# A change to a kernel

A Trainium2 kernel in raw Bass. Each change is traced through the code before it is run; then its result is given, and at the end why.

## The inputs

From the reference program:

~~~python
kernel_name = 'mk_gnn_resnorm_d4_gnn_r16_92e58b'
~~~

The reference program's inputs, by name, type and shape:

~~~text
x: float32 [12500, 64]
src: int32 [400000]
dst: int32 [400000]
edge_type_2: int32 [400000]
edge_weight: float32 [400000]
edge_weight_n2: float32 [400000]
L0_gnn_relation_emb: float32 [2, 64]
L0_gnn_att_w: float32 [128, 1]
L0_gnn_att_b: float32 [1]
L0_gnn_W_w: float32 [64, 64]
L0_gnn_W_b: float32 [64]
L1_gnn_W: float32 [64, 64]
L1_gnn_b: float32 [64]
~~~

## The kernel

This version passes the check below. Parts that the changes do not touch are left out, as marked.

~~~python
import concourse.bass as bass
from concourse import mybir
from concourse.alu_op_type import AluOpType as ALU
from contextlib import ExitStack
F32, I32, I16, BF16 = mybir.dt.float32, mybir.dt.int32, mybir.dt.int16, mybir.dt.bfloat16
ACT = mybir.ActivationFunctionType
AX = mybir.AxisListType
ds = bass.ds
P = 128
N, F, E = 12500, 64, 400000
C = E // P
GC = 5
NG = C // GC
Q = 125
CQ = C // Q
HQ = CQ // GC
GE = GC * P
T = (N + P - 1) // P
# ... lines 19 to 23 left out
KEYS = 2 * NP
ROWS = KEYS + P
# ... lines 26 to 96 stand in the diff
    return 16 * sum(GC if G00 + m < G0 else 1 for m in range(n % 2, n + 1, 2))
SLICES = [(0, 32), (32, 64), (64, 84), (84, T)]
ZONES = [(0, 25), (25, 50), (50, 74), (74, T)]
def program(nc, x, src, dst, edge_type_2, edge_weight, edge_weight_n2, rel, att_w, att_b, W0, b0, W1, b1, out):
    ctx = ExitStack()
    with ctx:
        def sb(name, shape, dt=F32):
            return ctx.enter_context(nc.sbuf_tensor(name, shape, dt))
        def sem(name):
            return ctx.enter_context(nc.semaphore(name))
        tables = [nc.dram_tensor(f"table{k}", (ROWS, F), F32, kind="Internal").ap() for k in range(NTAB)]
        xt = [nc.dram_tensor(f"xt{l}", (NP, F), F32, kind="Internal").ap() for l in range(3)]
# ... lines 109 to 114 left out
        w_d = nc.dram_tensor("w_d", (2, P, C), F32, kind="Internal").ap()
        src_i = sb("src_i", [P, C], I32)
        dst_l = sb("dst_l", [P, C])
# ... lines 118 to 124 stand in the diff
        key_f = arena[:, 0:C]
        same = arena[:, 3125:3765].bitcast(BF16)
        oh = arena[:, 3765:4085].bitcast(BF16)
# ... lines 128 to 130 left out
        blk0 = arena[:, 6005:6005 + BR * DT // 2].bitcast(BF16)
        lo0 = arena[:, 8455:8455 + BR * P].bitcast(BF16)
        at_sb = [arena[:, 9735 + p * 512:9735 + (p + 1) * 512] for p in range(2)]
        xb = [arena[:, 10759 + p * P:10759 + (p + 1) * P] for p in range(2)]
        xw = [arena[0:WD, 11015 + p * GC * F:11015 + (p + 1) * GC * F] for p in range(2)]
# ... lines 136 to 142 left out
        OW = GC * WD
        ohr = arena[:, 1950:1950 + OHR * OW]
# ... lines 145 to 167 left out
        iota_f = sb("iota_f", [P, P])
# ... lines 169 to 183 left out
        stat = sb("stat", [P, 3 * T])
# ... lines 185 to 189 left out
        wlim = sb("wlim", [Q, 1])
        epsc = sb("epsc", [P, 1])
        raw = [acc[0:Q, k * CQ * P:(k + 1) * CQ * P] for k in range(3)] + \
              [y[0:Q, k * CQ * P:(k + 1) * CQ * P] for k in range(2)]
        r_dst, r_src, r_key, r_w, r_w2 = raw
        key16 = acc[0:Q, 3 * CQ * P:3 * CQ * P + CQ * P // 2].bitcast(I16)
# ... lines 196 to 214 stand in the diff
        BK = 512
        ps_bt = ps[0:WD, 0:GE]
        ps_m = ps[:, 2 * BK:2 * BK + GC * F]
        ps_pair = [ps[:, (3 + 2 * p) * BK:(5 + 2 * p) * BK] for p in range(2)]
        ps_tr0 = [ps[:, (3 + p) * BK:(4 + p) * BK] for p in range(2)]
# ... lines 220 to 226 stand in the diff
        ps_B = [ps[:, (2 + p) * BK:(2 + p) * BK + BT_ * F] for p in range(2)]
        ps_O = [ps[:, (6 - p) * BK:(6 - p) * BK + BT_ * (F + 1)] for p in range(2)]
        const_done, ld_dst, ld_st, ld_w, ld_c, ld_x, xpad = (sem(n) for n in (
            "const_done", "ld_dst", "ld_st", "ld_w", "ld_c", "ld_x", "xpad"))
        key16_done, keyrow_w, list_done, tr_done, dch, zeros_done = (sem(n) for n in (
            "key16_done", "keyrow_w", "list_done", "tr_done", "dch", "zeros_done"))
        ev = [sem("ev_dve"), sem("ev_act")]
        wt_ps, wt_done = sem("wt_ps"), sem("wt_done")
        keyb_in = [sem(f"keyb_in{p}") for p in range(2)]
        xw_in = [sem(f"xw_in{p}") for p in range(2)]
        xb_in = [sem(f"xb_in{p}") for p in range(2)]
        same_done, bt_done, bts_done, m_done, msg_done, idx_done, rep_done = (sem(n) for n in (
            "same_done", "bt_done", "bts_done", "m_done", "msg_done", "idx_done", "rep_done"))
        scat = [sem(f"scat{k}") for k in range(NTAB)]
        blk0_done, lo0_done, lo0_step, blk0_sum, d0_add = (sem(n) for n in (
            "blk0_done", "lo0_done", "lo0_step", "blk0_sum", "d0_add"))
        at_ps, at_done, s_sum, s_add, cleared0, codes_done, xb_zero = (sem(n) for n in (
            "at_ps", "at_done", "s_sum", "s_add", "win_cleared", "codes_done", "xb_zero"))
        w_saved, w_back, win_zero = (sem(n) for n in ("w_saved", "w_back", "win_zero"))
# ... lines 246 to 249 left out
        cmin_done, cmin_w, cmin_l, base_done, base_w, base_l, rows_done = (sem(n) for n in (
            "cmin_done", "cmin_w", "cmin_l", "base_done", "base_w", "base_l", "rows_done"))
        bad_done, bad_w, nb_done, nb_w, nq_w, nq_l, tot_done = (sem(n) for n in (
            "bad_done", "bad_w", "nb_done", "nb_w", "nq_w", "nq_l", "tot_done"))
        passed = sem("passed")
        sum_done, e0, e0x, att_c, att_z = (sem(n) for n in ("sum_done", "e0", "e0x", "att_c", "att_z"))
        gath = [sem(f"gath{p}") for p in range(R)]
        blk_done, lo_done, blk_sum, d_add = ([sem(f"{n}{l}") for l in range(3)] for n in
                                             ("blk_done", "lo_done", "blk_sum", "d_add"))
# ... lines 259 to 264 stand in the diff
        f0_free, f0_row, f0_ld, f0_x, f0_same, f0_mm, f0_msg, f0_s = (sem(n) for n in (
            "f0_free", "f0_row", "f0_ld", "f0_x", "f0_same", "f0_mm", "f0_msg", "f0_s"))
        main_end, o_done, o_used = ([sem(f"{n}{l}") for l in range(3)] for n in ("main_end", "o_done", "o_used"))
        yl_done = sem("yl_done")
        ln, sq_done, sd_done, var_done, cen_done, x_new, x_out = (sem(n) for n in (
            "ln", "sq_done", "sd_done", "var_done", "cen_done", "x_new", "x_out"))
        block = ctx.enter_context(nc.Block())
        def wait_alone(eng, sem_, value):
            eng.wait_ge(sem_, value)
            if not isinstance(value, int):
                eng.sem_inc(passed, 1)
# ... lines 276 to 286 stand in the diff
                self.r = [eng.alloc_register(f"{nm}{k}") for k in range(4)]
                self.n = eng.alloc_register(f"{nm}_n")
# ... lines 289 to 294 left out
            def next(self):
                self.eng.reg_add(self.n, self.n, 1)
                return self.eng.snap(self.n, min_val=1, max_val=3 * C)
        x3 = xs[:, :].rearrange("p (j f) -> p j f", f=XW)
        def bc(ap, n, m):
            return ap.unsqueeze(2).to_broadcast([ap.shape[0], n, m])
# ... lines 301 to 315 left out
        win_x = win.rearrange("p (x s) -> p s x", s=T)
        @block.sync
        def _(sp):
# ... lines 319 to 338 left out
            sp.dma_start(x3[0:LAST, T - 1, 0:F], x[(T - 1) * P:N, :]).then_inc(ld_x, 16)
            sp.wait_ge(keyrow_w, 16)
            sp.wait_ge(rows_done, 1)
# ... lines 342 to 350 stand in the diff
                             key_rows[g:g + 1, :].to_broadcast([P, GE])).then_inc(keyb_in[n % 2], 16)
                if n >= 2:
                    sp.wait_ge(m_done, n - 1)
# ... lines 354 to 360 stand in the diff
                    for k, w in enumerate((w1_c, w12_c)):
                        sp.wait_ge(ev[0], evacuated(4 * per_list)[0])
                        sp.wait_ge(ev[1], evacuated(4 * per_list)[1])
                        sp.dma_start(w_d[k, :, :], w).then_inc(w_saved, 16)
# ... lines 365 to 404 left out
            for k in range(NTAB):
                sp.wait_ge(scat[k], landed(NT0 * GC)[k])
            sp.wait_ge(s_add, NU * NS0)
            sp.wait_ge(cleared0, NS0 * NU // UZ)
            for b in range(NB):
                if b >= 2:
                    sp.wait_ge(sum_done, b - 1)
                for k in range(NTAB):
                    sp.dma_start(stage[b % 2][:, k * BN:(k + 1) * BN].rearrange("p (j f) -> p j f", f=2 * F),
# ... lines 414 to 421 stand in the diff
                    wait_alone(sp, fix_free, sp.snap(sp.snap(fix.n, min_val=0, max_val=3 * C) + (l + 1), min_val=1, max_val=4 * C))
                    sp.dma_start(badg, nbad_d).then_inc(fix_row, 16)
                    sp.wait_ge(fix_row, 16 * (l + 1))
                    with sp.Fori(0, NG) as g:
                        with sp.If(fix.group(g) > 0):
                            with sp.Fori(0, GC) as k:
                                wait_alone(sp, fix_free, sp.snap(fix.next() + l, min_val=1, max_val=4 * C))
                                c = g * GC + k
                                sp.dma_start(fcol[:, 0:1], src[ds(c * P, P)].rearrange("(p o) -> p o", o=1)).then_inc(fix_ld, 16)
                                sp.dma_start(fcol[:, 1:2], dst[ds(c * P, P)].rearrange("(p o) -> p o", o=1)).then_inc(fix_ld, 16)
                                sp.dma_start(fbad[:, :], bad_d[ds(c * P, P)].rearrange("(p o) -> p o", o=1)).then_inc(fix_ld, 16)
# ... lines 433 to 438 stand in the diff
                    to = out if l == 3 else xt[l]
                    sp.dma_start(to[lo * P:whole * P, :].rearrange("(j p) f -> p j f", p=P),
                                 x3[:, lo:whole, 0:F]).then_inc(x_out, 16)
                if l < 3:
                    fixup(l)
            sp.dma_start(out[(T - 1) * P:N, :], x3[0:LAST, T - 1, 0:F]).then_inc(x_out, 16)
            sp.wait_ge(x_out, (4 * len(SLICES) + 1) * 16)
        @block.gpsimd
        def _(pool):
# ... lines 448 to 529 left out
        def _(act):
# ... lines 531 to 539 left out
            def codes(i):
# ... lines 541 to 543 left out
                for k in range(GC):
                    ins = act.activation(lo0[:, (r + k) * 2 * P:(r + k + 1) * 2 * P], iota2[:, :], ACT.Abs,
# ... lines 546 to 548 left out
                at = lo0[:, r * 2 * P:(r + GC) * 2 * P]
# ... lines 550 to 555 left out
            def turned(u):
                act.wait_ge(at_ps, u + 1)
                if u >= 2:
# ... lines 559 to 573 stand in the diff
                        act.wait_ge(scat[k], 16)
                if n >= 2:
                    code = codes_up_to(code, BLOCK0_END[n + 1])
# ... lines 577 to 600 left out
            for b in range(NB):
                square(0, b)
# ... lines 603 to 612 stand in the diff
                    if i >= 1:
                        act.wait_ge(lo_done[l], i)
                    o = (i * GC % BR) * P
                    for k in range(GC):
                        ins = act.activation(lo_d[:, k * P:(k + 1) * P], iota_f[:, 0:P], ACT.Abs,
                                             bias=nslo[:, i * GC + k:i * GC + k + 1])
                    ins.then_inc(lo_step, 1)
# ... lines 620 to 642 left out
        def _(pe):
            pe.wait_ge(const_done, 4)
            for b, (a, t, n) in enumerate(batches):
# ... lines 646 to 651 left out
                for k in range(n):
                    last = pe.transpose(ps_tr(b)[:, k, :], lists[a][0][:, (t + k) * P:(t + k + 1) * P],
                                        ident[0:Q, 0:Q])
                last.then_inc(tr_done, 1)
            pe.wait_ge(ld_c, 7 * 16)
            for k in range(2):
                last = pe.transpose(ps_O[0][0:F, k * F:(k + 1) * F], w_in[:, k * F:(k + 1) * F], ident[0:F, 0:F])
            last.then_inc(wt_ps, 1)
            pe.wait_ge(ev[0], evacuated(len(batches))[0])
            pe.wait_ge(ev[1], evacuated(len(batches))[1])
# ... lines 662 to 686 stand in the diff
                    last = pe.transpose(ps_tr0[u % 2][:, k * P:(k + 1) * P], win_x[:, 4 * i + k, :], ident[:, :])
                last.then_inc(at_ps, 1)
            def key_sums(u):
# ... lines 690 to 695 left out
                for k in range(min(4, T - 4 * i)):
                    last = pe.matmul(ps_s[u % 2][:, k * P:(k + 1) * P], at_sb[u % 2][:, k * P:(k + 1) * P], xb[s_ % 2],
# ... lines 698 to 704 stand in the diff
                for k in range(GC):
                    p = n % 2 * GC + k
                    last = pe.matmul(ps_bt[0:kw, k * P:(k + 1) * P], oh[:, p * WD:p * WD + kw], same[:, p * P:(p + 1) * P],
                                     start=True, stop=True)
                last.then_inc(bt_done, 1)
# ... lines 710 to 718 left out
                if n:
# ... lines 720 to 726 stand in the diff
            pe.wait_ge(tot_done, 1)
            with pe.If(fix.total() > 0):
                pe.wait_ge(f0_row, 16)
                pe.reg_mov(fix.n, 0)
                with pe.Fori(0, NG) as g:
                    with pe.If(fix.group(g) > 0):
                        with pe.Fori(0, GC):
                            wait_alone(pe, f0_same, fix.next())
# ... lines 735 to 766 left out
            for l in range(3):
                M = F + 1 if l == 0 else F
                lo_l = los.bitcast(BF16) if l == 0 else los
                blk_l = blk.bitcast(BF16) if l == 0 else blk
                def block_sums(b, l=l, lo_l=lo_l, blk_l=blk_l):
                    c, parts = BLOCKS[b]
                    pe.wait_ge(lo_done[l], c // GC + 1)
# ... lines 774 to 782 stand in the diff
                def flush_zone(zi, l=l, M=M, dv=dv):
                    s_, z = zi // FZ, zi % FZ
                    if z == 0:
                        pe.wait_ge(d_add[l], SEGS[s_ + 1])
                        if s_:
                            pe.wait_ge(f_add[l], s_)
                    for t in range(*ZONES[z]):
                        last = pe.matmul(ps_f[0:M, :], xs[:, t * XW:t * XW + M], dv[:, t, :], start=(t == 0),
# ... lines 791 to 838 left out
        def _(dve):
            v = dve
            links = [0]
            def link(ins):
                links[0] += 1
                ins.then_inc(dch, 1)
                v.wait_ge(dch, links[0])
# ... lines 846 to 850 left out
            link(v.scalar_tensor_tensor(r_key, r_src.bitcast(I32), 2.0, r_key.bitcast(I32), ALU.mult, ALU.add))
            link(v.tensor_copy(r_src, r_src.bitcast(I32)))
            v.sem_inc(list_done, 2)
# ... lines 854 to 860 stand in the diff
                    for i, k in enumerate(parts):
                        o = sum(parts[:i])
                        each(r3[:, :, i], c3[:, :, o:o + k], m, k)
                    b0 += m * len(parts)
            def least(row, cols, m, k):
                if k == 1:
                    v.tensor_copy(row, cols[:, :, 0])
                else:
                    v.tensor_reduce(row, cols, AX.X, ALU.min)
            def spread_row(row, cols, m, k):
                if k == 1:
# ... lines 872 to 900 stand in the diff
            v.tensor_scalar(iota2[:, 0:P], iota_i[:, 0:P], 2.0, None, ALU.mult)
# ... lines 902 to 908 stand in the diff
            v.wait_ge(ld_w, 32)
            v.wait_ge(rows_done, 1)
            v.wait_ge(base_w, 16)
            v.sem_inc(list_done, 1)
            v.tensor_tensor(r_w2, r_w, r_w2, ALU.mult).then_inc(list_done, 1)
            v.wait_ge(base_l, 16)
            v.tensor_tensor(r_dst.rearrange("q (t e) -> q t e", t=CQ), d1, bc(base_q[:, :], CQ, P),
                            ALU.subtract).then_inc(list_done, 1)
# ... lines 917 to 924 left out
            def keys0(n):
# ... lines 926 to 944 stand in the diff
                if n >= IDXS:
# ... lines 946 to 951 left out
            def row(ap, m):
# ... lines 953 to 958 left out
            def dense_keys(lo, hi, tmp):
                link(v.tensor_single_scalar(tmp, src_i[:, lo:hi], P.bit_length() - 1, ALU.arith_shift_right))
                link(v.scalar_tensor_tensor(kd[:, lo:hi], kd[:, lo:hi], float(T), tmp, ALU.mult, ALU.add))
                link(v.tensor_single_scalar(tmp, src_i[:, lo:hi], P - 1, ALU.bitwise_and))
                link(v.tensor_single_scalar(nslo[:, lo:hi], tmp, -1.0, ALU.mult))
# ... lines 964 to 976 left out
            def scores():
# ... lines 978 to 984 left out
                link(v.tensor_scalar(relc[:, :], relc[:, :], attb[:, 0:1], None, ALU.add))
                v.sem_inc(att_z, 1)
            def block_hots0(b):
# ... lines 988 to 996 stand in the diff
                while b < NB0 and (BLOCKS[b][0] + BLOCKS[b][1] <= BR or
                                   BLOCK_OF[BLOCKS[b][0] + BLOCKS[b][1] - 1 - BR] < added):
# ... lines 999 to 1015 stand in the diff
                w = min(4, T - 4 * i) * P
                at = acc[:, i * 4 * P:i * 4 * P + w]
# ... lines 1018 to 1020 left out
                if s_:
                    v.wait_ge(s_add, u - NU + 1)
                v.wait_ge(s_sum, u + 1)
                if s_ == 0:
# ... lines 1025 to 1034 stand in the diff
            hot = 0
            for n in range(NT0):
                if n + 1 < NT0:
# ... lines 1038 to 1052 left out
                if n == 6:
                    link(v.memset(win[:, WD * T:2 * WD * T], 0.0))
                    hot = hots0_up_to(hot, 0)
# ... lines 1056 to 1068 stand in the diff
            v.wait_ge(msg_done, NT0)
            v.sem_inc(f0_free, 1)
# ... lines 1071 to 1126 left out
            def scale(k):
                v.wait_ge(sd_done, k + 1)
                link(v.reciprocal(rstd, var))
                for lo, hi in SLICES:
                    v.tensor_tensor(xv[:, lo:hi, :], yv[:, lo:hi, :], bc(rstd[:, lo:hi], hi - lo, F),
                                    ALU.mult).then_inc(x_new, 1)
            for b in range(NB + 1):
                if b < NB:
                    centre(0, b)
# ... lines 1136 to 1144 stand in the diff
                    if l == 0:
                        v.sem_inc(fix_one, T)
                    v.wait_ge(fix_row, 16 * (l + 1))
                    with v.Fori(0, NG) as g:
                        with v.If(fix.group(g) > 0):
                            with v.Fori(0, GC) as k:
                                n = fix.next()
                                wait_alone(v, fix_g, v.snap(n * 16, min_val=16, max_val=16 * 3 * C))
# ... lines 1153 to 1157 left out
                                with v.Fori(0, T) as j:
# ... lines 1159 to 1168 left out
                                    wait_alone(v, fix_mm, v.snap(n * T + j + 1, min_val=1, max_val=3 * C * T + T))
                                    at = acc[0:M, ds(j * P, P)]
                                    v.tensor_tensor(at, at, ps_x[0:M, :], ALU.add)
                                v.drain()
                                v.sem_inc(fix_free, 1)
                        v.sem_inc(passed, 1)
# ... lines 1175 to 1226 stand in the diff
                def tail_add(n, flushed, l=l, M=M):
                    at = acc[0:M, ds(cols.value(n), WD)]
# ... lines 1229 to 1233 left out
                    v.tensor_tensor(at, at, ps_w[n % 2][0:M, :], ALU.add).then_inc(acc_add[l], 1)
                def hots_up_to(b, added):
                    while b < NBLK and (BLOCKS[b][0] + BLOCKS[b][1] <= BR or
                                        BLOCK_OF[BLOCKS[b][0] + BLOCKS[b][1] - 1 - BR] < added):
                        block_hots(b)
                        b += 1
# ... lines 1240 to 1253 stand in the diff
                            flush_add(zi // FZ, n)
                    for b in range(BLOCK_END[n], BLOCK_END[n + 1]):
# ... lines 1256 to 1258 left out
                v.wait_ge(acc_add[l], NT)
# ... lines 1260 to 1310 left out
~~~

## The check

Each version is built for the chip and then run in the instruction-level simulator with its race detector on. The run must end, and the outputs must be finite and agree with the reference within bounds. A version can fail by a data race, a semaphore race, a deadlock, NaN or inf, wrong values, a read of memory that it has not written, or a refusal by the build. The simulator fills memory that was never written with NaN and refuses most reads of bytes that still belong to an earlier tile. The race detector takes semaphore waits and drains, with what follows from them, as order. Queue order serves between TensorE's matmuls and transposes, except in the row-tile case below; on another engine it does not order a compute instruction's write after an earlier compute instruction's read, whatever the distance. It also counts as data races, when nothing orders them, two engines on one PSUM bank and 32-partition quadrant, reads included; two matmuls from different row tiles of one tiling mode into one bank and quadrant; and two Pool instructions in which different Q7 cores both read or both write the same 16 partitions, the cores being counted from each operand's start partition. A wait on an engine's compute instruction covers its earlier compute instructions. Most reads of SBUF or PSUM bytes last written under another tensor's name are refused, padding included.

## Change 1, to the kernel above

~~~diff
--- before.py
+++ after.py
@@ -26,71 +26,79 @@
 EPS = 1e-5
 NTAB = 3
 XW = F + 1
-CD = 1100
+CD = 1300
 NT = (C - CD) // GC
 G0 = CD // GC
 D = 5
 DT = D * T
 WD = 64
+WC = 96
+FAR = 65536.0
 R = 6
 OHR = 3
 BR = 10
 PSD = 3
 FZ = 4
-C0 = 900
+C0 = 1000
 G00 = C0 // GC
 NT0 = NG - G00
 MSGS = 2
 IDXS = 4
 UZ = 5
-PARTS = [(0, 300, (5,)), (300, 500, (3, 2)), (500, 755, (2, 2, 1)), (755, CD, (1, 1, 1, 1, 1))]
-BLOCKS = [(g + sum(parts[:i]), k) for a, b, parts in PARTS for g in range(a, b, GC) for i, k in enumerate(parts)]
+PARTS = [(0, 200, (5,), 4), (200, 300, (3, 2), 4), (300, 500, (2, 2, 1), 4), (500, 700, (1, 1, 1, 1, 1), 3),
+         (700, 1050, (1, 1, 1, 1, 1), 4), (1050, CD, (1, 1, 1, 1, 1), D)]
+BLOCKS = [(g + sum(parts[:i]), k) for a, b, parts, _ in PARTS for g in range(a, b, GC) for i, k in enumerate(parts)]
 NBLK = len(BLOCKS)
 BLOCK_OF = [b for b, (_, k) in enumerate(BLOCKS) for _ in range(k)]
-def segments():
+def rows_of(c):
+    return next((d for _, b, _, d in PARTS if c < b), WD)
+ROWS_OF = [rows_of(c) for c, _ in BLOCKS]
+NB0 = BLOCK_OF[C0 - 1] + 1
+def segments(blocks_n, width):
     first, base = [], None
-    for b, (c, _) in enumerate(BLOCKS):
-        at = N * (c / C) ** 2
-        if base is None or at - base > WD - D - 6:
+    for b in range(blocks_n):
+        at = N * (BLOCKS[b][0] / C) ** 2
+        if base is None or at - base > width - D - 6:
             first.append(b)
             base = at
-    return first + [NBLK]
-SEGS = segments()
+    return first + [blocks_n], [s for s, (a, z) in enumerate(zip(first, first[1:] + [blocks_n])) for _ in range(a, z)]
+SEGS, SEG_OF = segments(NBLK, WC)
 NSEG = len(SEGS) - 1
-SEG_OF = [s for s in range(NSEG) for _ in range(SEGS[s], SEGS[s + 1])]
-def slots(blocks_n, block_cost, zone_cost, zones_per, slots_n, first):
-    segs_n = SEG_OF[blocks_n - 1] + 1
-    per = (sum(block_cost[:blocks_n]) + segs_n * zones_per * zone_cost) / (slots_n - 6 - first)
+SEGS0, SEG_OF0 = segments(NB0, WD)
+NS0 = len(SEGS0) - 1
+def slots(seg_of, block_cost, zone_cost, zones_per, slots_n, first):
+    blocks_n, segs_n = len(seg_of), seg_of[-1] + 1
+    per = (sum(block_cost) + segs_n * zones_per * zone_cost) / (slots_n - 6 - first)
     blocks, zones = [0], [0]
     b = z = 0
     spent = 0.0
     for n in range(slots_n):
         due = per * (n + 1 - first)
-        while spent < due and z < segs_n * zones_per and b and z < zones_per * (SEG_OF[b - 1] + 1) and \
-                (b == blocks_n or SEG_OF[b] != SEG_OF[b - 1]) and b == blocks[-1]:
+        while spent < due and z < segs_n * zones_per and b and z < zones_per * (seg_of[b - 1] + 1) and \
+                (b == blocks_n or seg_of[b] != seg_of[b - 1]) and b == blocks[-1]:
             z += 1
             spent += zone_cost
-        while spent < due and b < blocks_n and (b == 0 or SEG_OF[b] == SEG_OF[b - 1] or
-                                                (z == zones_per * SEG_OF[b] and b == blocks[-1])):
+        while spent < due and b < blocks_n and (b == 0 or seg_of[b] == seg_of[b - 1] or
+                                                (z == zones_per * seg_of[b] and b == blocks[-1])):
             b += 1
             spent += block_cost[b - 1]
         blocks.append(b)
         zones.append(z)
     assert b == blocks_n and z == segs_n * zones_per
     return blocks, zones
-BLOCK_END, ZONE_END = slots(NBLK, [max(0.86 * k, 0.5 * k + 0.8) for _, k in BLOCKS], 25.0 / FZ, FZ, NT, 0)
-NB0 = BLOCK_OF[C0 - 1] + 1
-NS0 = SEG_OF[NB0 - 1] + 1
-SEG0_END = [min(SEGS[s_ + 1], NB0) for s_ in range(NS0)]
+BLOCK_END, ZONE_END = slots(SEG_OF, [max(0.17 * k * d, 0.1 * k * d + 0.16 * d) for (_, k), d in zip(BLOCKS, ROWS_OF)],
+                            25.0 / FZ, FZ, NT, 0)
 NU = -(-T // 4)
-BLOCK0_END, ZONE0_END = slots(NB0, [0.64 * k + 1.2 for _, k in BLOCKS], 11.0, NU // UZ, NT0, 8)
+BLOCK0_END, ZONE0_END = slots(SEG_OF0, [0.13 * k * d + 0.24 * d for (_, k), d in zip(BLOCKS[:NB0], ROWS_OF)],
+                              11.0, NU // UZ, NT0, 8)
 def gathered(l, n):
     per_layer = (NT - n % R + R - 1) // R
     return (l * per_layer + n // R + 1) * 16 * GC
-ND = -(-NBLK // 4) * 4
-NTT = -(-NT // 4) * 4
+def padded(n):
+    return -(-n // 8) * 8
+ND, ND0, NTT = padded(NBLK), padded(NB0), padded(NT)
 NCB = CD - C0
-XB_AT = [min(n for n in range(NT0) if BLOCK0_END[n + 1] > SEGS[s_]) for s_ in range(NS0)]
+XB_AT = [min(n for n in range(NT0) if BLOCK0_END[n + 1] > SEGS0[s_]) for s_ in range(NS0)]
 def landed(n):
     return [16 * (1 + len(range(k, n, NTAB))) for k in range(NTAB)]
 def xw_loads(n):
@@ -118,7 +126,7 @@
         big = sb("big", [P, 2 * CQ * P + 2 * C])
         y = big[:, 0:2 * CQ * P]
         w1_c, w12_c = (big[:, 2 * CQ * P + k * C:2 * CQ * P + (k + 1) * C] for k in range(2))
-        dinfo = sb("dinfo", [1, ND + NTT + 32 + NCB], I32)
+        dinfo = sb("dinfo", [1, ND + ND0 + NTT + 32 + 32 + padded(NCB)], I16)
         xs = sb("xs", [P, T * XW])
         acc = sb("acc", [P, NP])
         arena = sb("arena", [P, 11700])
@@ -196,19 +204,20 @@
         cm_i = w1_c[0:1, :].bitcast(I32)
         cm_f = w12_c[0:1, :]
         brow = w1_c[0:1, :]
-        bmin, segb, boff = (arena[0:1, 6005 + k * ND:6005 + k * ND + NBLK] for k in range(3))
-        gmin = arena[0:1, 6005 + 3 * ND:6005 + 3 * ND + NT]
-        sbase = arena[0:1, 6005 + 3 * ND + NTT:6005 + 3 * ND + NTT + NSEG]
+        bmin, segb, boff, segb0, boff0 = (arena[0:1, 3125 + k * ND:3125 + k * ND + m] for k, m in enumerate(
+            (NBLK, NBLK, NBLK, NB0, NB0)))
+        gmin = arena[0:1, 3125 + 5 * ND:3125 + 5 * ND + NT]
+        sbase, sbase0 = (arena[0:1, 2800 + k * 32:2800 + k * 32 + m] for k, m in enumerate((NSEG, NS0)))
         nq_row = stat[0:1, 0:Q]
-        cols_i = dinfo[:, ND:ND + NTT]
-        bases_i = dinfo[:, ND + NTT:ND + NTT + 32]
-        cbase_i = dinfo[:, ND + NTT + 32:ND + NTT + 32 + NCB]
+        offs_i, offs0_i, cols_i, bases_i, bases0_i, cbase_i = (
+            dinfo[:, sum(m[:k]):sum(m[:k + 1])] for m in [(ND, ND0, NTT, 32, 32, padded(NCB))] for k in range(6))
         si = y[:, 0:CD].bitcast(I32)
         badr = r_src
         kd = dst_l[:, 0:CD]
         nslo = src_i[:, 0:CD].bitcast(F32)
         nkt = key_f[:, 0:C0]
-        dense = y[:, 0:WD * T]
+        dense = big[:, 0:WC * T]
+        w_l = w12_c
         win = big[:, 0:2 * WD * T]
         stage = [big[:, 2 * CQ * P + p * NTAB * BN:2 * CQ * P + (p + 1) * NTAB * BN] for p in range(2)]
         ps = ctx.enter_context(nc.psum_tensor("ps", [P, 4096], F32))
@@ -220,7 +229,7 @@
         ps_s = [ps[:, (5 + p) * BK:(6 + p) * BK] for p in range(2)]
         ps_d = [ps[:, k * BK:k * BK + DT] for k in range(PSD)]
         ps_w = [ps[:, (3 + p) * BK:(3 + p) * BK + WD] for p in range(2)]
-        ps_f = ps[:, 5 * BK:5 * BK + WD]
+        ps_f = ps[:, 5 * BK:5 * BK + WC]
         ps_x = ps[:, 6 * BK:6 * BK + P]
         iota_p = ps[:, 7 * BK:7 * BK + DT]
         ps_T = ps[0:F, 0:BN]
@@ -259,6 +268,7 @@
         flush_done, cleared, f_add = ([sem(f"{n}{l}") for l in range(3)] for n in ("flush_done", "cleared", "f_add"))
         oh_done, agg_done, acc_zero, acc_add = ([sem(f"{n}{l}") for l in range(3)] for n in
                                                          ("oh_done", "agg_done", "acc_zero", "acc_add"))
+        oh_plain = [sem(f"oh_plain{l}") for l in range(1, 3)]
         lo_step = sem("lo_step")
         fix_free, fix_row, fix_ld, fix_g, fix_one, fix_mm = (sem(n) for n in (
             "fix_free", "fix_row", "fix_ld", "fix_g", "fix_one", "fix_mm"))
@@ -276,11 +286,11 @@
         class Row:
             def __init__(self, eng, nm, row, most):
                 self.eng, self.row, self.most = eng, row, most
-                self.r = [eng.alloc_register(f"{nm}{k}") for k in range(4)]
+                self.r = [eng.alloc_register(f"{nm}{k}") for k in range(8)]
             def value(self, i):
-                if i % 4 == 0:
-                    self.eng.load(self.r, self.row[:, i:i + 4])
-                return self.eng.snap(self.r[i % 4], min_val=0, max_val=self.most)
+                if i % 8 == 0:
+                    self.eng.load(self.r, self.row[:, i:i + 8])
+                return self.eng.snap(self.r[i % 8], min_val=0, max_val=self.most)
         class Fix:
             def __init__(self, eng, nm):
                 self.eng = eng
@@ -342,9 +352,10 @@
             sp.wait_ge(xb_zero, 2)
             cols = Row(sp, "sp_c", cols_i, N - WD)
             chunk_bases = Row(sp, "sp_k", cbase_i, N - D)
-            bases = Row(sp, "sp_s", bases_i, N - WD)
+            bases = Row(sp, "sp_s", bases0_i, N - WD)
             for n in range(NT0):
                 g = G00 + n
+                kw = rows_of(g * GC)
                 if n >= 2:
                     sp.wait_ge(same_done, n - 1)
                 sp.dma_start(keyb[:, n % 2 * GE:(n % 2 + 1) * GE],
@@ -354,7 +365,7 @@
                 if g < G0:
                     for k in range(GC):
                         at = chunk_bases.value(n * GC + k)
-                        sp.dma_start(xw[n % 2][0:D, k * F:(k + 1) * F], x[ds(at, D), :]).then_inc(xw_in[n % 2], 16)
+                        sp.dma_start(xw[n % 2][0:kw, k * F:(k + 1) * F], x[ds(at, kw), :]).then_inc(xw_in[n % 2], 16)
                 else:
                     sp.dma_start(xw[n % 2][:, 0:F], x[ds(cols.value(g - G0), WD), :]).then_inc(xw_in[n % 2], 16)
                 if n == 2:
@@ -414,8 +425,7 @@
                                  tables[k][b * 2 * BN:(b + 1) * 2 * BN, :].rearrange("(j p two) f -> p j (two f)", p=P, two=2)
                                  ).then_inc(tb_in[b % 2], 16)
             sp.wait_ge(sum_done, NB)
-            for k, w in enumerate((w1_c, w12_c)):
-                sp.dma_start(w, w_d[k, :, :]).then_inc(w_back, 16)
+            sp.dma_start(w_l, w_d[0, :, :]).then_inc(w_back, 16)
             sp.reg_mov(fix.n, 0)
             def fixup(l):
                 with sp.If(fix.total() > 0):
@@ -433,6 +443,9 @@
                         sp.sem_inc(passed, 1)
                 sp.sem_inc(passed, 1)
             for l in range(4):
+                if l == 2:
+                    sp.wait_ge(main_end[1], 1)
+                    sp.dma_start(w_l, w_d[1, :, :]).then_inc(w_back, 16)
                 for s_, (lo, hi) in enumerate(SLICES):
                     sp.wait_ge(x_new, len(SLICES) * l + s_ + 1)
                     whole = min(hi, T - 1) if l == 3 else hi
@@ -559,15 +572,21 @@
                     act.wait_ge(s_sum, u - 1)
                 w = min(4, T - u % NU * 4) * P
                 act.copy(at_sb[u % 2][:, 0:w], ps_tr0[u % 2][:, 0:w]).then_inc(at_done, 1)
+            def zone_clear0(z):
+                i = z % (NU // UZ) * UZ * 4
+                at = win_x[:, i:min(i + UZ * 4, T), :]
+                act.mul(at, at, 0.0).then_inc(cleared0, 1)
             code = 0
             for n in range(NT0):
                 act.wait_ge(bt_done, n + 1)
                 if n:
                     act.wait_ge(m_done, n)
-                kw = D if G00 + n < G0 else WD
+                kw = rows_of((G00 + n) * GC)
                 act.copy(bts[0:kw, :], ps_bt[0:kw, :]).then_inc(bts_done, 1)
-                for u in range(ZONE0_END[n] * UZ, ZONE0_END[n + 1] * UZ):
-                    turned(u)
+                for z in range(ZONE0_END[n], ZONE0_END[n + 1]):
+                    for u in range(z * UZ, (z + 1) * UZ):
+                        turned(u)
+                    zone_clear0(z)
                 if n == 2:
                     act.wait_ge(codes_done, 1)
                     for k in range(NTAB):
@@ -603,10 +622,10 @@
             root(0)
             steps = 0
             for l in range(3):
-                weight = [None, w1_c, w12_c][l]
+                weight = [None, w_l, w_l][l]
                 lo_l = los.bitcast(BF16) if l == 0 else los
-                if l == 1:
-                    act.wait_ge(w_back, 32)
+                if l:
+                    act.wait_ge(w_back, l * 16)
                 for i in range(CD // GC):
                     if i >= BR // GC:
                         act.wait_ge(blk_sum[l], BLOCK_OF[(i - BR // GC) * GC + GC - 1] + 1)
@@ -662,25 +681,26 @@
             pe.wait_ge(wt_done, 2)
             def block_sums0(b):
                 c, parts = BLOCKS[b]
-                s_ = SEG_OF[b]
+                s_ = SEG_OF0[b]
                 pe.wait_ge(lo0_done, c // GC + 1)
                 pe.wait_ge(blk0_done, b + 1)
                 if b >= 2:
                     pe.wait_ge(d0_add, b - 1)
                 if s_:
                     pe.wait_ge(s_add, NU * s_)
+                w = ROWS_OF[b] * T
                 for k in range(parts):
                     r = (c + k) % BR
                     for t in range(2):
                         q = (r * 2 + t) * P
-                        last = pe.matmul(ps_pair[b % 2][:, t * BK:t * BK + DT], lo0[:, q:q + P],
-                                         blk0[:, r * DT:(r + 1) * DT], start=(k == 0), stop=(k == parts - 1),
+                        last = pe.matmul(ps_pair[b % 2][:, t * BK:t * BK + w], lo0[:, q:q + P],
+                                         blk0[:, r * DT:r * DT + w], start=(k == 0), stop=(k == parts - 1),
                                          skip_group_check=True)
                 last.then_inc(blk0_sum, 1)
             def turn(u):
                 s_, i = u // NU, u % NU
                 if i == 0:
-                    pe.wait_ge(d0_add, SEG0_END[s_])
+                    pe.wait_ge(d0_add, SEGS0[s_ + 1])
                 if u >= 2:
                     pe.wait_ge(at_done, u - 1)
                 for k in range(min(4, T - 4 * i)):
@@ -698,7 +718,7 @@
                                      start=True, stop=True)
                 last.then_inc(s_sum, 1)
             for n in range(NT0):
-                kw = D if G00 + n < G0 else WD
+                kw = rows_of((G00 + n) * GC)
                 pe.wait_ge(same_done, n + 1)
                 if n:
                     pe.wait_ge(bts_done, n)
@@ -720,7 +740,7 @@
                     pe.wait_ge(msg_done, n)
                 pe.wait_ge(xw_in[n % 2], xw_loads(n))
                 for k in range(GC):
-                    rhs = xw[n % 2][0:kw, k * F:(k + 1) * F] if kw == D else xw[n % 2][:, 0:F]
+                    rhs = xw[n % 2][:, 0:F] if kw == WD else xw[n % 2][0:kw, k * F:(k + 1) * F]
                     last = pe.matmul(ps_m[:, k * F:(k + 1) * F], bts[0:kw, k * P:(k + 1) * P], rhs, start=True, stop=True)
                 last.then_inc(m_done, 1)
             fix = Fix(pe, "pe_f")
@@ -774,9 +794,10 @@
                     pe.wait_ge(blk_done[l], b + 1)
                     if b >= PSD:
                         pe.wait_ge(d_add[l], b - PSD + 1)
+                    w = ROWS_OF[b] * T
                     for k in range(parts):
                         r = (c + k) % BR
-                        last = pe.matmul(ps_d[b % PSD], lo_l[:, r * P:(r + 1) * P], blk_l[:, r * DT:(r + 1) * DT],
+                        last = pe.matmul(ps_d[b % PSD][:, 0:w], lo_l[:, r * P:(r + 1) * P], blk_l[:, r * DT:r * DT + w],
                                          start=(k == 0), stop=(k == parts - 1))
                     last.then_inc(blk_sum[l], 1)
                 dv = dense.rearrange("p (d s) -> p s d", s=T)
@@ -854,7 +875,7 @@
             v.tensor_copy(key16, r_key).then_inc(key16_done, 1)
             def per_block(rows, c_view, each):
                 b0 = 0
-                for c0, c1, parts in PARTS:
+                for c0, c1, parts, _ in PARTS:
                     m = (c1 - c0) // GC
                     r3 = rows[:, b0:b0 + m * len(parts)].rearrange("o (g i) -> o g i", i=len(parts))
                     c3 = c_view[:, c0:c1].rearrange("o (g k) -> o g k", k=GC)
@@ -872,29 +893,42 @@
                     v.tensor_copy(cols[:, :, 0], row)
                 else:
                     v.tensor_copy(cols, bc(row, m, k))
+            def spread_bases(row, to, bases, segs):
+                for s_ in range(len(segs) - 1):
+                    ins = v.tensor_copy(bases[:, s_:s_ + 1], row[:, segs[s_]:segs[s_] + 1])
+                link(ins)
+                link(v.tensor_scalar(bases, bases, float(N - (WC if segs is SEGS else WD)), None, ALU.min))
+                for s_ in range(len(segs) - 1):
+                    ins = v.tensor_copy(to[:, segs[s_]:segs[s_ + 1]],
+                                        bases[:, s_:s_ + 1].to_broadcast([1, segs[s_ + 1] - segs[s_]]))
+                link(ins)
             v.wait_ge(cmin_l, 16)
             link(v.tensor_copy(cm_f, cm_i))
             per_block(bmin, cm_f, least)
             link(v.tensor_reduce(gmin, cm_f[:, CD:C].rearrange("o (g k) -> o g k", k=GC), AX.X, ALU.min))
             link(v.tensor_scalar(gmin, gmin, float(N - WD), None, ALU.min))
-            for s_ in range(NSEG):
-                ins = v.tensor_copy(sbase[:, s_:s_ + 1], bmin[:, SEGS[s_]:SEGS[s_] + 1])
-            link(ins)
-            link(v.tensor_scalar(sbase, sbase, float(N - WD), None, ALU.min))
-            for s_ in range(NSEG):
-                ins = v.tensor_copy(segb[:, SEGS[s_]:SEGS[s_ + 1]], sbase[:, s_:s_ + 1].to_broadcast([1, SEGS[s_ + 1] - SEGS[s_]]))
-            link(ins)
+            spread_bases(bmin, segb, sbase, SEGS)
+            spread_bases(bmin[:, 0:NB0], segb0, sbase0, SEGS0)
             link(v.tensor_tensor(boff, bmin, segb, ALU.subtract))
-            link(v.tensor_scalar(boff, boff, 0.0, float(WD - D), ALU.max, ALU.min))
+            link(v.tensor_scalar(boff, boff, 0.0, float(WC - D), ALU.max, ALU.min))
             link(v.tensor_tensor(bmin, boff, segb, ALU.add))
+            b0 = bmin[:, 0:NB0]
+            link(v.tensor_tensor(boff0, b0, segb0, ALU.subtract))
+            link(v.tensor_scalar(boff0, boff0, 0.0, float(WD - D), ALU.max, ALU.min))
+            link(v.tensor_tensor(b0, boff0, segb0, ALU.add))
+            link(v.tensor_tensor(segb0, b0, segb[:, 0:NB0], ALU.subtract))
+            link(v.tensor_scalar(boff[:, 0:NB0], segb0, 0.0, float(WC - D), ALU.max, ALU.min))
+            link(v.tensor_tensor(segb0, segb0, boff[:, 0:NB0], ALU.not_equal))
+            link(v.scalar_tensor_tensor(b0, segb0, FAR, b0, ALU.mult, ALU.add))
             per_block(bmin, brow, spread_row)
             v.tensor_copy(brow[:, CD:C].rearrange("o (g k) -> o g k", k=GC), bc(gmin, NT, GC)).then_inc(base_done, 1)
-            link(v.tensor_scalar(boff, boff, float(T), None, ALU.mult))
-            v.tensor_copy(dinfo[:, 0:NBLK], boff)
-            v.tensor_copy(dinfo[:, ND:ND + NT], gmin)
-            v.tensor_copy(dinfo[:, ND + NTT:ND + NTT + NSEG], sbase)
+            v.tensor_scalar(offs_i[:, 0:NBLK], boff, float(T), None, ALU.mult)
+            v.tensor_scalar(offs0_i[:, 0:NB0], boff0, float(T), None, ALU.mult)
+            v.tensor_copy(cols_i[:, 0:NT], gmin)
+            v.tensor_copy(bases_i[:, 0:NSEG], sbase)
+            v.tensor_copy(bases0_i[:, 0:NS0], sbase0)
             v.wait_ge(base_done, 1)
-            v.tensor_copy(cbase_i, brow[:, C0:CD]).then_inc(rows_done, 1)
+            v.tensor_copy(cbase_i[:, 0:NCB], brow[:, C0:CD]).then_inc(rows_done, 1)
             v.wait_ge(const_done, 4)
             v.tensor_copy(iota_f[:, :], iota_i[:, 0:P])
             v.tensor_copy(iota_p, iota_i[:, :])
@@ -902,7 +936,8 @@
             v.tensor_scalar(iota2[:, P:2 * P], iota_i[:, 0:P], 2.0, 1.0, ALU.mult, ALU.add)
             v.memset(epsc[:, :], EPS)
             link(v.memset(wlim[:, :], float(WD)))
-            v.memset(wlim[0:G0 // HQ, :], float(D))
+            for _, c1, _, rows in reversed(PARTS):
+                link(v.memset(wlim[0:c1 // CQ, :], float(rows)))
             v.memset(nb_i[:, :], 0)
             link(v.tensor_copy(trash_f[:, :], trash_i[:, :]))
             evacuate(v, v.tensor_copy, 0, 0, 2 * per_list)
@@ -926,19 +961,17 @@
                 v.wait_ge(keyb_in[n % 2], (n // 2 + 1) * 16)
                 if n >= 2:
                     v.wait_ge(bt_done, n - 1)
-                kw = D if G00 + n < G0 else WD
                 for k in range(GC):
                     p = n % 2 * GC + k
                     c = (G00 + n) * GC + k
                     ins = v.scalar_tensor_tensor(same[:, p * P:(p + 1) * P], keyb[:, p * P:(p + 1) * P], key_f[:, c:c + 1],
                                                  lower[:, :], ALU.is_equal, ALU.mult, accum_out=rep[:, k:k + 1])
                 ins.then_inc(rep_done, 1)
-                for k in range(GC):
-                    p = n % 2 * GC + k
-                    c = (G00 + n) * GC + k
-                    ins = v.tensor_scalar(oh[:, p * WD:p * WD + kw], iota_f[:, 0:kw], dst_l[:, c:c + 1], None,
-                                          ALU.is_equal)
-                ins.then_inc(same_done, 1)
+                c = (G00 + n) * GC
+                kw = rows_of(c)
+                v.tensor_tensor(oh[:, n % 2 * OW:(n % 2 + 1) * OW].rearrange("p (k d) -> p k d", k=GC)[:, :, 0:kw],
+                                iota_p[:, 0:kw].unsqueeze(1).to_broadcast([P, GC, kw]),
+                                bc(dst_l[:, c:c + GC], GC, kw), ALU.is_equal).then_inc(same_done, 1)
                 v.wait_ge(rep_done, n + 1)
                 v.tensor_scalar(trash[:, :], rep[:, :], 1.0, trash_f[:, 0:1], ALU.is_gt, ALU.mult).then_inc(e0, 1)
                 v.wait_ge(e0, n + 1)
@@ -988,9 +1021,10 @@
                 c, parts = BLOCKS[b]
                 if c + parts > BR:
                     v.wait_ge(blk0_sum, BLOCK_OF[c + parts - 1 - BR] + 1)
+                w = ROWS_OF[b] * T
                 for k in range(parts):
                     r = (c + k) % BR
-                    ins = v.tensor_scalar(blk0[:, r * DT:(r + 1) * DT], iota_p, kd[:, c + k:c + k + 1], None,
+                    ins = v.tensor_scalar(blk0[:, r * DT:r * DT + w], iota_p[:, 0:w], kd[:, c + k:c + k + 1], None,
                                           ALU.is_equal)
                 ins.then_inc(blk0_done, 1)
             def hots0_up_to(b, added):
@@ -999,17 +1033,18 @@
                     block_hots0(b)
                     b += 1
                 return b
-            offs0 = Row(v, "dve_z", dinfo[:, 0:ND], (WD - D) * T)
+            offs0 = Row(v, "dve_z", offs0_i, (WD - D) * T)
             win_t = win.rearrange("p (t c) -> p t c", t=2)
             def block_add0(b):
-                s_ = SEG_OF[b]
-                if b == SEGS[s_]:
+                s_ = SEG_OF0[b]
+                if b == SEGS0[s_]:
                     v.wait_ge(cleared0, s_ * (NU // UZ))
-                at = win_t[:, :, ds(offs0.value(b), DT)]
+                w = ROWS_OF[b] * T
+                at = win_t[:, :, ds(offs0.value(b), w)]
                 if b:
                     v.wait_ge(d0_add, b)
                 v.wait_ge(blk0_sum, b + 1)
-                v.tensor_tensor(at, at, ps_pair[b % 2].rearrange("p (t c) -> p t c", t=2)[:, :, 0:DT],
+                v.tensor_tensor(at, at, ps_pair[b % 2].rearrange("p (t c) -> p t c", t=2)[:, :, 0:w],
                                 ALU.add).then_inc(d0_add, 1)
             def key_add(u):
                 s_, i = u // NU, u % NU
@@ -1025,10 +1060,6 @@
                     v.tensor_copy(at, ps_s[u % 2][:, 0:w]).then_inc(s_add, 1)
                 else:
                     v.tensor_tensor(at, at, ps_s[u % 2][:, 0:w], ALU.add).then_inc(s_add, 1)
-            def zone_clear0(z):
-                v.wait_ge(at_ps, (z + 1) * UZ)
-                i = z % (NU // UZ) * UZ * 4
-                v.memset(win.rearrange("p (x s) -> p x s", s=T)[:, :, i:min(i + UZ * 4, T)], 0.0).then_inc(cleared0, 1)
             yv = y[:, 0:T * F].rearrange("p (j f) -> p j f", f=F)
             xv = x3[:, :, 0:F]
             keys0(0)
@@ -1056,13 +1087,14 @@
                 if n == 10:
                     bad_total()
                 if n == G0 - G00 + 1:
-                    dense_keys(C0, CD, stat[:, 0:NCB].bitcast(I32))
+                    for lo in range(C0, CD, 2 * T):
+                        hi = min(lo + 2 * T, CD)
+                        dense_keys(lo, hi, stat[:, 0:hi - lo].bitcast(I32))
                 if n > 6:
                     hot = hots0_up_to(hot, BLOCK0_END[n])
                 for z in range(ZONE0_END[n], ZONE0_END[n + 1]):
                     for u in range(z * UZ, (z + 1) * UZ):
                         key_add(u)
-                    zone_clear0(z)
                 for b in range(BLOCK0_END[n], BLOCK0_END[n + 1]):
                     block_add0(b)
                     hot = hots0_up_to(hot, b + 1)
@@ -1136,9 +1168,9 @@
                 if b:
                     spread(0, b - 1)
             scale(0)
-            offs = Row(v, "dve_o", dinfo[:, 0:ND], (WD - D) * T)
+            offs = Row(v, "dve_o", offs_i, (WC - D) * T)
             cols = Row(v, "dve_c", cols_i, N - WD)
-            bases = Row(v, "dve_s", bases_i, N - WD)
+            bases = Row(v, "dve_s", bases_i, N - WC)
             v.reg_mov(fix.n, 0)
             def fixup(l, M, weight):
                 with v.If(fix.total() > 0):
@@ -1175,52 +1207,59 @@
                 v.sem_inc(passed, 1)
             for l in range(3):
                 M = F + 1 if l == 0 else F
-                weight = [None, w1_c, w12_c][l]
+                weight = [None, w_l, w_l][l]
                 blk_l = blk.bitcast(BF16) if l == 0 else blk
                 v.wait_ge(x_new, (l + 1) * len(SLICES))
                 if l == 0:
                     link(v.memset(gbuf.rearrange("p (k f) -> p k f", f=XW)[:, :, F:XW], 1.0))
-                if l == 1:
-                    v.wait_ge(w_back, 32)
-                link(v.memset(dense, 0.0))
+                    link(v.memset(dense[:, T * F:], 0.0))
+                else:
+                    v.wait_ge(w_back, l * 16)
+                link(v.memset(dense[:, 0:T * F], 0.0))
+                def tail_oh(n):
+                    q = (n % OHR) * OW
+                    return ohr[:, q:q + OW].rearrange("p (k d) -> p k d", k=GC)
                 def tail_hots(n, l=l, weight=weight):
                     if n >= OHR:
                         v.wait_ge(agg_done[l], n - OHR + 1)
-                    q = (n % OHR) * OW
                     c = CD + n * GC
-                    for k in range(GC):
-                        to = ohr[:, q + k * WD:q + (k + 1) * WD]
-                        if weight is None:
-                            ins = v.tensor_scalar(to, iota_f[:, 0:WD], dst_l[:, c + k:c + k + 1], None, ALU.is_equal)
-                        else:
-                            ins = v.tensor_scalar(to, iota_f[:, 0:WD], dst_l[:, c + k:c + k + 1],
-                                                  weight[:, c + k:c + k + 1], ALU.is_equal, ALU.mult)
-                    ins.then_inc(oh_done[l], 1)
+                    v.tensor_tensor(tail_oh(n), iota_p[:, 0:WD].unsqueeze(1).to_broadcast([P, GC, WD]),
+                                    bc(dst_l[:, c:c + GC], GC, WD),
+                                    ALU.is_equal).then_inc(oh_done[l] if weight is None else oh_plain[l - 1], 1)
+                def tail_weights(n, l=l, weight=weight):
+                    if weight is None:
+                        return
+                    c = CD + n * GC
+                    v.wait_ge(oh_plain[l - 1], n + 1)
+                    v.tensor_tensor(tail_oh(n), tail_oh(n), bc(weight[:, c:c + GC], GC, WD),
+                                    ALU.mult).then_inc(oh_done[l], 1)
                 def block_hots(b, l=l, blk_l=blk_l):
                     c, parts = BLOCKS[b]
                     if c + parts > BR:
                         v.wait_ge(blk_sum[l], BLOCK_OF[c + parts - 1 - BR] + 1)
+                    w = ROWS_OF[b] * T
                     for k in range(parts):
                         r = (c + k) % BR
-                        ins = v.tensor_scalar(blk_l[:, r * DT:(r + 1) * DT], iota_p, kd[:, c + k:c + k + 1], None,
+                        ins = v.tensor_scalar(blk_l[:, r * DT:r * DT + w], iota_p[:, 0:w], kd[:, c + k:c + k + 1], None,
                                               ALU.is_equal)
                     ins.then_inc(blk_done[l], 1)
                 def block_add(b, l=l):
                     s_ = SEG_OF[b]
                     if b == SEGS[s_] and s_:
                         v.wait_ge(cleared[l], s_ * FZ)
-                    at = dense[:, ds(offs.value(b), DT)]
+                    w = ROWS_OF[b] * T
+                    at = dense[:, ds(offs.value(b), w)]
                     if b:
                         v.wait_ge(d_add[l], b)
                     v.wait_ge(blk_sum[l], b + 1)
-                    v.tensor_tensor(at, at, ps_d[b % PSD], ALU.add).then_inc(d_add[l], 1)
+                    v.tensor_tensor(at, at, ps_d[b % PSD][:, 0:w], ALU.add).then_inc(d_add[l], 1)
                 def zone_clear(zi, l=l, M=M):
                     s_, z = zi // FZ, zi % FZ
                     lo, hi = ZONES[z]
                     v.wait_ge(flush_done[l], zi + 1)
                     v.memset(dense.rearrange("p (d s) -> p d s", s=T)[:, :, lo:hi], 0.0).then_inc(cleared[l], 1)
                 def flush_add(s_, added, l=l, M=M):
-                    at = acc[0:M, ds(bases.value(s_), WD)]
+                    at = acc[0:M, ds(bases.value(s_), WC)]
                     v.wait_ge(acc_add[l], added)
                     v.wait_ge(flush_done[l], (s_ + 1) * FZ)
                     v.tensor_tensor(at, at, ps_f[0:M, :], ALU.add).then_inc(f_add[l], 1)
@@ -1240,14 +1279,18 @@
                     return b
                 v.wait_ge(acc_zero[l], 1)
                 tail_hots(0)
+                tail_hots(1)
+                tail_weights(0)
                 hot = hots_up_to(0, 0)
-                tail_hots(1)
+                tail_weights(1)
                 for n in range(NT):
                     if n:
                         tail_add(n - 1, ZONE_END[n] // FZ)
                     if n + 2 < NT:
                         tail_hots(n + 2)
                     hot = hots_up_to(hot, BLOCK_END[n])
+                    if n + 2 < NT:
+                        tail_weights(n + 2)
                     for zi in range(ZONE_END[n], ZONE_END[n + 1]):
                         zone_clear(zi)
                         if zi % FZ == FZ - 1:
~~~

### Trace

1. Hunks in order.
 - Constants: `CD` 1300, `C0` 1000, new `WC` 96, `FAR`, a row count per part, and separate segment lists `SEGS` and `SEGS0`.
 - `dinfo` becomes I16 and `Row` loads 8 registers.
 - Scratch rows move to `arena` 3125 and 2800.
 - `dense` widens to `WC*T`, `ps_f` to 96 columns, and one `w_l` replaces the two weight buffers.
 - `oh_plain` is added. SP loads `xw` by `kw` and reloads `w_l` before layer 2.
 - `zone_clear0` moves from DVE to ACT.
 - PE and DVE use widths `ROWS_OF[b]*T`. `spread_bases` is new, `wlim` has several levels, and `oh` and `ohr` are built by one `tensor_tensor`, with weights in a second pass.

2. Counts. Blocks are 40+40+120+200+350+250 = 1000, so `ND`=1000. `NB0` = 40+40+120+200+300 = 700, so `ND0`=704. `NT`=365 gives `NTT`=368, and `NCB`=300 pads to 304. `dinfo` is 1000+704+368+32+32+304 = 2440 I16 = 4880 bytes, below the old 1280*4 = 5120. The largest stored offset is 91*98 = 8918 and the largest base is 12495, so both fit I16. Every sub-row starts at a multiple of 8. The last `cbase_i` load reads 300..303, which the printed copy does not write. The passing version likewise padded 638 to 640 and 405 to 408; the lines that would fill `dinfo` are left out.

3. Segments. Blocks below chunk 1300 reach about 12500*(1300/3125)^2 = 2163 rows. With a step just over 85 that gives about 26 segments. Below 1000 the reach is 1280, and with a step just over 53 that gives about 24. Both fit the 32 slots.

4. Memory of `big`: 6400+6250 = 12650 columns. `dense` takes 0..9408. `w1_c` is 6400..9525 and `w12_c` is 9525..12650. Does `dense` touch `w_l`? No, 9408 < 9525. The new part, 6272..9408, overlaps `stage`. Its memset follows `v.wait_ge(x_new, ...)`, which comes after `scale(0)` and so after the summing pass over `stage`. On later layers `zone_clear` covers all 96 rows over all four zones, so 6272..9408 is zero again, and `y` (0..6272) is cleared by `link(v.memset(dense[:, 0:T * F], 0.0))`.

5. `w_l`. Layer 1 waits `w_back` 16 and layer 2 waits 32. SP issues the second load after `sp.wait_ge(main_end[1], 1)`. Do readers remain? DVE reads in `tail_weights`, then `oh_done`, PE, `acc_add`. ACT's reads feed `lo_done`, `blk_sum`, `d_add`. The `main_end` increment is left out; by name it ends this chain. `fixup(1)` on DVE also takes `weight`, and SP does not visibly wait for its last chunk. That path runs only when `fix.total() > 0`.

6. Is the fixup path entered on sorted input? The code's model has 2*N*c/C^2 = 0.00256*c rows per chunk: 1.8 at 700, 2.7 at 1050, 3.3 at 1300. The limits are 3, 4 and 5. Part 0..200 with five chunks advances about 2.5 rows against 4. The limits follow the distribution, so the path looks unused, though the data is not printed.

7. `wlim` for q: reversed parts write [0:52]=5, [0:42]=4, [0:28]=3, [0:20]=4, [0:12]=4, [0:8]=4. Each is linked. This matches `rows_of` at c = 25q.

8. `FAR`. Where phase 0's block base minus the later layers' segment base falls outside 0 to `WC - D`, 65536 is added to the base, so dst minus base is negative and the edge is bad. The product with T is 6.4 million, exact in fp32. `cbase_i` copies only `brow[:, C0:CD]`, past all `b0` blocks, so no huge base reaches a DMA address.

9. ACT's `zone_clear0`. Zone z clears the slots its five `turned` calls cover: `i = z % 5 * 20`. The last `turned(u)` waits `at_ps` u+1, so the transposes that read the zone are complete. DVE's adds before it are ordered through PE's `wait_ge(d0_add, SEGS0[s_ + 1])`. The next add waits `cleared0` at `s_*5`. Values are finite, so multiplying by 0.0 gives zero. Cycle? ACT slot n needs `m_done` n, which is PE slot n-1, and DVE's wait in slot n is met by ACT's same slot, after DVE has issued `keys0(n+1)` and its `key_add` calls. It closes.

10. Widths. For a 4-row block w=392: `blk0` writes 392, the matmul reads 392 and writes 392 with `start` at k=0, and the add reads 392. At 5 rows w=490 < 512. Largest window access: 59*98+392 = 6174, below 6272, the half width of `win`. For `dense`, 8918+490 = 9408. Exact.

11. `oh` by `tensor_tensor` reads `iota_p` in bank 7. `ps_pair` holds banks 3..6, `ps_s` 5 and 6, `ps_x` 6. No other printed phase view is in bank 7. One input is PSUM and one SBUF; the Trainium skill's PSUM page allows VectorE one PSUM tensor input. The size is 640 bf16 in 320 words. `bt_done` n-1 guards the reuse.

12. `ohr`: `tail_hots` signals `oh_plain`, and `tail_weights` waits n+1 before its in-place multiply, then signals `oh_done`. Layer 0 signals `oh_done` directly. Slots n%3: n+2 waits `agg_done` n, and PE has what it needs from n-1. No cycle.

13. `dense_keys(C0, CD)` needs 300 columns while `stat` has 294. The split into 196 and 104 fits and each step is linked. At n=61 chunks up to 1299 were consumed by `keys0(59)`.

14. Scratch rows. `bmin` to `gmin` take 3125..8490 in partition 0, before `same`, `oh` and `blk0` are made by DVE after `rows_done`. `sbase` at 2800 lies inside `key_f` (0..3125). Could ACT evacuate part of the key list there while DVE computes bases? `list_done` has already risen by 2, so PE may transpose. DVE's share, `evacuate(v, ..., 0, 0, 2 * per_list)`, comes after the bases, so PE runs only as far as its PSUM buffers. If the source list is first, ACT cannot reach `key_f` by then; if the key list is first, this is a race. The list order and `ps_tr` are left out, so it stays open.

15. `b0` is reassigned inside the DVE function, which makes it local there only; `per_block` has its own. No printed DVE line uses the bias of that name.

16. `eng.load` of eight I16 values: the Trainium skill does not say how a register load widens 16 bits. No printed line contradicts it.

17. Weighing. Widths, counts, clears and waits close. Two places remain possible: `sbase` inside `key_f`, and the `w_l` reload against a taken `fixup(1)`. Neither is shown to happen. The riskiest new access is ACT's clear of `win_x`, closed by `act.wait_ge(at_ps, u + 1)` and DVE's `v.wait_ge(cleared0, s_ * (NU // UZ))`. The forecast is a pass, with a data race as the alternative.

Verdict before the run: it passes the check (chance of passing: 64 in 100).

### Result

The version failed with a data race.

~~~text
RaceCondition: Single-core race (core 0)
WRITE(arena) without proper synchronization with prior op READ(arena) that updates scat2 to 16, but this WRITE only waited on scat2 >= 0. The prior op is SDMA packets on SWDGE queue 0 (qPoolDynamic) engines 0,1,2,3,4,5,6,7,8,9,10,11,12,13,14,15 (#2 on engine 0).
Prior Instruction I-6697 :  PL DMACopy out=[dt.float32@table2_set:[[788, 2048], [1, 1], [1, 788]]] in=[dt.float32@arena_set+8455:[[11700, 128], [0, 16], [1, 788]]] queue=qPoolDynamic mode=Copy oob_is_err=True cce_op=AluOpType.bypass single_packet=False ant_dge_precooked=False  update:S[scat2]+=16
Current Instruction I-99480 : DVE TensorReduce out=[dt.float32@arena_set+8125:[[11700, 1], [1, 365]]] in=[dt.float32@big_set+10825:[[12650, 1], [5, 365], [1, 5]]] op=AluOpType.min axis=AxisListType.X  update:S[dch]++1
~~~

## Trying a fix

The prior read is the Pool DMA that fills `table2` from `arena` column 8455, 788 columns on 128 partitions. The current write is the DVE minimum `gmin`, 365 columns from 8125. The change spaces all five preceding rows by `ND` = 1000, so `gmin` starts at 3125 + 5000 and ends at 8490. Columns 8455 to 8489 are shared, and no wait on `scat2` precedes it. Step 14 compared these rows with later tiles only. Before the change the rows ended at 8365. This repair keeps all rows below 8455. `segb0` and `boff0` need only `ND0` = 704 columns each, so packing frees enough room, whereas a wait would serialise the fill. `sbase` and `sbase0` at 2800 share `key_f`; they fit after `gmin` too.

~~~diff
--- before.py
+++ after.py
@@ -205,8 +205,9 @@
         cm_f = w12_c[0:1, :]
         brow = w1_c[0:1, :]
-        bmin, segb, boff, segb0, boff0 = (arena[0:1, 3125 + k * ND:3125 + k * ND + m] for k, m in enumerate(
-            (NBLK, NBLK, NBLK, NB0, NB0)))
-        gmin = arena[0:1, 3125 + 5 * ND:3125 + 5 * ND + NT]
-        sbase, sbase0 = (arena[0:1, 2800 + k * 32:2800 + k * 32 + m] for k, m in enumerate((NSEG, NS0)))
+        bmin, segb, boff, segb0, boff0 = (arena[0:1, 3125 + a:3125 + a + m] for a, m in (
+            (0, NBLK), (ND, NBLK), (2 * ND, NBLK), (3 * ND, NB0), (3 * ND + ND0, NB0)))
+        g_at = 3125 + 3 * ND + 2 * ND0
+        gmin = arena[0:1, g_at:g_at + NT]
+        sbase, sbase0 = (arena[0:1, g_at + NTT + k * 32:g_at + NTT + k * 32 + m] for k, m in enumerate((NSEG, NS0)))
         nq_row = stat[0:1, 0:Q]
         offs_i, offs0_i, cols_i, bases_i, bases0_i, cbase_i = (
~~~

The rows now end at 3125 + 3000 + 1408 + 368 + 64 = 7965, below 8455, and nothing remains in `key_f`. No tile grows. Later users of columns 3125 to 7965 on DVE and SP follow `rows_done`. Columns 4085 to 6005 are partly named in left-out lines, so an early user there is possible. The reload of `w_l`, the sixteen-bit register loads and their padding were not reached by the failed run and may hide a second fault. Chance of passing: 70 in 100.

The patched version passed the check.

The pass confirms that packing the rows removes the overlap: `gmin` now ends at 7898. The patched version was not run on a chip. This cures the fault by separate addresses and gives up no overlap and no part of the change. Moving `sbase` and `sbase0` out of `key_f` was not tested alone; that ACT evacuates there was only a doubt over left-out lines. The ends 8365 and 7965 given in the try count all 32 slots kept for each row of segment bases; the columns written end a little earlier.

## Why change 1 failed

The rule comes from the message and from the Trainium skill's DMA page: only the full completion count, not a partial one, shows that a DMA is finished, so an engine may write bytes that the DMA reads when the write is ordered after that count, and here nothing orders it. Before the change no wait protected these lines, only disjoint addresses. A chip is exposed too: a late read would copy row minima into the table (not run).

The trace in hindsight. Step 14 went wrong. It gave the extent of the rows correctly, then listed only `same`, `oh` and `blk0` as the overlaid buffers. `blk0` ends where `lo0 = arena[:, 8455:...]` begins, so the rows' last columns sat in `lo0` unexamined. For `bmin` to `gmin` the step looked only at later DVE writers, not at an earlier DMA still reading the region.

The printed code hints at an earlier user: ACT does `act.wait_ge(scat[k], 16)` for each table in slot 2. `landed` starts at `16 * (1 + ...)`, one DMA per table before any message scatter. Together these suggest a table DMA whose source is that region.

The `sbase` doubt inside `key_f` was never shown to be a fault; the patched version moves those rows behind `gmin`, so it no longer has the overlap. Step 17 was wrong to leave only two places possible: the overlap of `gmin` with `lo0` was a third, and its claim that widths, counts, clears and waits close did not cover it.

To carry over. When a resized constant stretches scratch rows carved from a shared arena, compare their whole new extent with every view that it overlaps, and look for any engine or DMA that may still be using those bytes. A wait such as `scat[k]` at 16 before another engine's reuse can reveal one.
